# A change to a kernel

A Trainium2 kernel in raw Bass. Each change is traced through the code before it is run; then its result is given, and at the end why.

## The inputs

From the reference program:

~~~python
kernel_name = 'mk_flamingo_gated_d2_seqx_r8_4687a1'
~~~

The reference program's inputs, by name, type and shape:

~~~text
x: float32 [4, 256, 128]
ctx_1024: float32 [4, 512, 128]
g_xattn: float32 [2]
g_ffn: float32 [2]
L0_xattn_Wq: float32 [128, 128]
L0_xattn_bq: float32 [128]
L0_xattn_Wkv: float32 [256, 128]
L0_xattn_bkv: float32 [256]
L0_xattn_q_gamma: float32 [8]
L0_xattn_q_beta: float32 [8]
L0_xattn_k_gamma: float32 [8]
L0_xattn_k_beta: float32 [8]
L0_xattn_Wproj: float32 [128, 128]
L0_xattn_bproj: float32 [128]
L0_ffn_gate_w: float32 [8, 128]
L0_ffn_w_gate: float32 [512, 128]
L0_ffn_w_up: float32 [512, 128]
L0_ffn_w_down: float32 [128, 512]
L0_ffn_A1: float32 [8, 16, 128]
L0_ffn_B1: float32 [8, 512, 16]
L0_ffn_A3: float32 [8, 16, 128]
L0_ffn_B3: float32 [8, 512, 16]
L0_ffn_A2: float32 [8, 16, 512]
L0_ffn_B2: float32 [8, 128, 16]
L1_xattn_ln_m_g: float32 [128]
L1_xattn_ln_m_b: float32 [128]
L1_xattn_ln_l_g: float32 [128]
L1_xattn_ln_l_b: float32 [128]
L1_xattn_Wq: float32 [128, 1024]
L1_xattn_Wkv: float32 [128, 2048]
L1_xattn_Wout: float32 [1024, 128]
L1_ffn_gate_w: float32 [128, 8]
L1_ffn_gate_b: float32 [8]
L1_ffn_W1: float32 [8, 128, 512]
L1_ffn_b1: float32 [8, 512]
L1_ffn_W2: float32 [8, 512, 128]
L1_ffn_b2: float32 [8, 128]
~~~

## The kernel

This version passes the check below. Parts that the changes do not touch are left out, as marked.

~~~python
from contextlib import ExitStack
import concourse.bass as bass
from concourse import mybir
F32 = mybir.dt.float32
F32R = mybir.dt.float32r
BF16 = mybir.dt.bfloat16
I32 = mybir.dt.int32
U32 = mybir.dt.uint32
ALU = mybir.AluOpType
ACT = mybir.ActivationFunctionType
AX = mybir.AxisListType.X
P = 128
# ... lines 13 to 16 left out
class Signal:
    def __init__(self, sem, per_batch, before=0):
        self.sem, self.per_batch, self.before = sem, per_batch, before
    def after(self, b, k):
        return b * self.per_batch + (self.before + k)
def flamingo(nc, t_in, out):
    x_d, ctx_d = t_in["x"], t_in["ctx_1024"]
    B, NQ, D = x_d.shape
    NC_ = ctx_d.shape[1]
    TQ, TC = NQ // P, NC_ // P
    TK = TC + TQ
    NK = NC_ + NQ
    H = 16
    D0 = D // H
    D1 = t_in["L1_xattn_Wq"].shape[1] // H
    E, R = t_in["L0_ffn_A1"].shape[:2]
# ... lines 33 to 39 left out
    SK = 96
    G0 = (TC + TQ) * H
    NPAIR = H // 2
    QUAD = 4
# ... lines 44 to 48 left out
    KEYS_AT = (SBUF_END - 4 * H * NK) // 32 * 32
    assert D == P and E * R == P and NQ == 256 and NC_ == 512 and D1 == 64 and SR <= SK
    with ExitStack() as ctx:
# ... lines 52 to 54 left out
        def signal(name, per_batch=0, before=0):
            s = Signal(ctx.enter_context(nc.semaphore(name)), per_batch, before)
            signals[name] = s
            return s
# ... lines 59 to 71 left out
        wkv_h = sb("wkv_h", [P, 2, NPAIR, P], F32R)
        wkv_l = sb("wkv_l", [P, 2, NPAIR, P], F32R)
# ... lines 74 to 102 left out
        kv_h = sb("kv_h", [P, NK], F32R)
        kv_l = sb("kv_l", [P, NK], F32R)
        v0 = sb("v0", [P, TC, V0C])
        area_k = nc.alloc_sbuf_tensor_at("area_k", [P, H * NK], F32, offset=KEYS_AT)
        keys = nc.alloc_sbuf_tensor_at("keys", [P, H, NK], F32R, offset=KEYS_AT)
# ... lines 108 to 118 left out
        lg = sb("lg", [P, TQ, E])
# ... lines 120 to 131 left out
        o1 = area_o[:, :].rearrange("p (h q) -> p h q", h=NPAIR)
# ... lines 133 to 137 left out
        stack = area_k[:, 7680:7680 + G0 * SK // 2].bitcast(BF16).rearrange("p (g r) -> p g r", r=SK)
        kq = area_v[:, :].bitcast(BF16).rearrange("p (h n) -> p h n", h=H)
        v1 = area_v[:, :].rearrange("p (t n) -> p t n", t=TK)
        w2 = area_v[:, 0:FC * E * P].rearrange("p (c n) -> p c n", c=FC)
        p0 = area_p[:, 0:PR0 * TC * NQ].rearrange("p (s k q) -> p s k q", s=PR0, q=NQ)
        p1 = area_p[:, 0:PR1 * TK * NQ].rearrange("p (s n) -> p s n", s=PR1)
# ... lines 144 to 153 left out
        xm = area_p[:, 0:2048].rearrange("p (e q) -> p e q", e=E)
        hid1 = area_p[:, 2048:3072].rearrange("p (c q) -> p c q", c=FC)
        maskb = area_p[:, 3072:4096].bitcast(BF16).rearrange("p (t e d) -> p t e d", t=TQ, e=E)
        sel = area_p[:, 4096:5120].rearrange("p (e d) -> p e d", e=E)
        maskp = area_p[:, 5120:5376].rearrange("p (t n) -> p t n", t=TQ)
        maskT = area_p[:, 5376:5632]
        probT = area_p[:, 5632:5888]
# ... lines 161 to 165 left out
        gate0_raw = area_p[0:E, 3072:3072 + P]
        raw_q = area_p[:, 2048:3072].rearrange("p (n d) -> p n d", d=P)
        ps = ctx.enter_context(nc.psum_tensor("ps", [P, 8 * BANK], F32))
        def bank(i, n=1):
# ... lines 170 to 183 stand in the diff
        s_bias = signal("s_bias")
        s_raw = signal("s_raw")
        s_rawkv = signal("s_rawkv")
        s_small = signal("s_small")
        s_zero = signal("s_zero")
        s_const = signal("s_const")
        s_wT = signal("s_wT")
        s_wT_copied = signal("s_wT_copied")
        s_whigh = signal("s_whigh")
        s_wlow = signal("s_wlow")
# ... lines 194 to 198 left out
        s_out = signal("s_out", 16, before=1)
# ... lines 200 to 204 left out
        e_k = signal("e_k", NPAIR)
# ... lines 206 to 214 left out
        e_v = signal("e_v", TK)
        e_klat = signal("e_klat", 4)
        e_q = signal("e_q", NPAIR)
        e_max1 = signal("e_max1", H)
        e_st1 = signal("e_st1", 3 * H)
        e_pv1 = signal("e_pv1", NPAIR)
        e_den1 = signal("e_den1", NPAIR)
        e_y1 = signal("e_y1", 2)
        e_route1 = signal("e_route1", 5)
# ... lines 224 to 229 left out
        a_kH = signal("a_kH", NPAIR)
# ... lines 231 to 237 left out
        a_v = signal("a_v", TK)
        a_latH = signal("a_latH", 1)
        a_klat = signal("a_klat", 4)
        a_qH = signal("a_qH", NPAIR)
# ... lines 242 to 244 left out
        a_maskT = signal("a_maskT", 1)
# ... lines 246 to 248 left out
        d_cn = signal("d_cn", 1)
        d_cL = signal("d_cL", 1)
# ... lines 251 to 256 stand in the diff
        d_x = signal("d_x", 4, before=1)
        d_gap = signal("d_gap", 1)
# ... lines 259 to 265 left out
        d_qL = signal("d_qL", NPAIR)
        d_max1 = signal("d_max1", H)
        d_diag1 = signal("d_diag1", H)
        d_o1 = signal("d_o1", NPAIR)
# ... lines 270 to 272 left out
        d_xm = signal("d_xm", 2)
        g_cn = signal("g_cn", 1)
# ... lines 275 to 281 stand in the diff
        g_step = signal("g_step", 2 * (H - 2) + 1)
        g_ahead = signal("g_ahead", 1)
# ... lines 284 to 290 left out
        def _(sp):
# ... lines 292 to 297 left out
            raw_loads = [
# ... lines 299 to 306 left out
                (raw[:, W_B2, :].rearrange("p (e r) -> p e r", e=E), W["L0_ffn_B2"].rearrange("e d r -> d e r")),
                (gate0_raw, W["L0_ffn_gate_w"]),
            ]
            for c in range(FC):
                for to, name in ((W_B1, "L0_ffn_B1"), (W_B3, "L0_ffn_B3")):
                    raw_loads.append((raw[:, to + c, :].rearrange("p (e r) -> p e r", e=E),
# ... lines 313 to 320 left out
            small = [
# ... lines 322 to 327 left out
                (b1[0:E, :], W["L1_ffn_b1"]), (b2[0:E, :], W["L1_ffn_b2"]),
# ... lines 329 to 348 left out
            def batch(b, last):
                if not last:
# ... lines 351 to 353 left out
                sp.wait_ge(e_pv1.sem, e_pv1.after(b, NPAIR))
                for c in range(FC):
                    sp.dma_start(w2[:, c, :].rearrange("p (e d) -> p e d", e=E),
# ... lines 357 to 365 left out
        def _(pool):
            pool.memset(ident[:, :], 0.0).then_inc(s_const.sem, 1)
            pool.wait_ge(s_const.sem, 1)
            pool.affine_select(out=ident[:, :], in_=ident[:, :], compare_op=ALU.not_equal, fill=1.0, base=0,
                               pattern=[[-1, P]], channel_multiplier=1).then_inc(s_const.sem, 1)
            pool.memset(v0[:, :, :], 1.0)
            pool.memset(b1[:, :], 0.0)
            pool.memset(b2[:, :], 0.0).then_inc(s_zero.sem, 1)
            pool.memset(onesb[:, :], 1.0)
            pool.memset(onesf[:, :], 1.0)
            pool.iota(iota_col[:, :], [[1, P]], base=0, channel_multiplier=0, allow_small_or_imprecise_dtypes=True)
            pool.iota(iota_er[:, :, :], [[1, E], [0, R]], base=0, channel_multiplier=0,
                      allow_small_or_imprecise_dtypes=True)
            pool.iota(iota_ed[:, :, :], [[1, E], [0, P]], base=0, channel_multiplier=0,
# ... lines 380 to 384 left out
            def context_ahead(n):
                pool.wait_ge(d_cn.sem, d_cn.after(n, 1))
                pool.tensor_tensor(cn[:, :, :], cn[:, :, :],
                                   lnm_g[:, :].rearrange("p (o d) -> p o d", o=1).to_broadcast([P, TC, P]),
                                   ALU.mult).then_inc(g_ahead.sem, 1)
                pool.wait_ge(g_ahead.sem, g_ahead.after(n, 1))
                pool.tensor_tensor(cn[:, :, :], cn[:, :, :],
                                   lnm_b[:, :].rearrange("p (o d) -> p o d", o=1).to_broadcast([P, TC, P]),
                                   ALU.add).then_inc(g_cn.sem, 1)
            def pad_ahead():
                pool.memset(stack[:, :, SR:SK], 0.0).then_inc(g_pad.sem, 1)
            pool.wait_ge(s_bias.sem, 16 * BIAS_LOADS)
            context_ahead(0)
            pool.wait_ge(s_whigh.sem, 1)
            pool.tensor_tensor(wkv_l[:, 0, :, :], raw_kv[:, 0, :, :], wkv_h[:, 0, :, :],
                               ALU.subtract).then_inc(s_wlow.sem, 1)
            pad_ahead()
            pool.tensor_tensor(wkv_l[:, 1, :, :], raw_kv[:, 1, :, :], wkv_h[:, 1, :, :],
                               ALU.subtract).then_inc(s_wlow.sem, 1)
            pool.tensor_tensor(wq_l[:, :, :], raw_q, wq_h[:, :, :], ALU.subtract).then_inc(s_wlow.sem, 1)
            def batch(b, last):
# ... lines 406 to 414 left out
                for h in range(H - 2):
# ... lines 416 to 427 left out
                    if h == CN_HEAD and not last:
                        context_ahead(b + 1)
                if not last:
# ... lines 431 to 437 left out
        def _(act):
            def copy(to, of):
                return act.activation(to, of, ACT.Copy)
            def weights_out(n):
                act.wait_ge(s_wT.sem, n + 1)
# ... lines 443 to 448 stand in the diff
                copy(xT0[:, :], bank(0)[:, 0:NQ]).then_inc(a_xT0.sem, 1)
                act.wait_ge(e_ctxT.sem, e_ctxT.after(n, 1))
                copy(ctxT[:, :], bank(1)).then_inc(a_ctxT.sem, 1)
                act.wait_ge(e_cnT.sem, e_cnT.after(n, 1))
                copy(kv_h[:, 0:NC_], bank(2)).then_inc(a_cH.sem, 1)
            operands_ahead(0)
            act.wait_ge(s_rawkv.sem, 32)
            copy(wkv_h[:, :, :, :], raw_kv)
            copy(wq_h[:, :, :], raw_q).then_inc(s_whigh.sem, 1)
            for n in range(1, 8):
                weights_out(n)
            act.wait_ge(s_wT.sem, 9)
# ... lines 461 to 479 stand in the diff
                    for half in range(2):
# ... lines 481 to 488 stand in the diff
                        copy(o0[:, g, :], bank(6 + g % 2)[:, 0:NQ]).then_inc(a_o0.sem, 1)
                act.wait_ge(e_pv0.sem, e_pv0.after(b, NQUAD))
                copy(o0[:, NQUAD - 1, :], bank(6 + (NQUAD - 1) % 2)[:, 0:NQ]).then_inc(a_o0.sem, 1)
                def values_out(t):
                    act.wait_ge(e_v.sem, e_v.after(b, t + 1))
                    copy(v1[:, t, :], bank(V_BANK[t], 2)).then_inc(a_v.sem, 1)
                values_out(0)
                act.wait_ge(e_o0.sem, e_o0.after(b, 2))
                copy(o0_T, bank(2)[:, 0:NQ]).then_inc(a_oT.sem, 1)
# ... lines 498 to 500 left out
                copy(xT[:, :], bank(4)[:, 0:NQ]).then_inc(a_xT.sem, 1)
# ... lines 502 to 510 left out
                copy(zT, bank(6)[:, 0:NQ]).then_inc(a_zT.sem, 1)
                act.wait_ge(d_latT.sem, d_latT.after(b, 1))
                copy(kv_h[:, NC_:NK], latT).then_inc(a_latH.sem, 1)
                def keys_of_latents(r):
                    act.wait_ge(e_klat.sem, e_klat.after(b, r + 1))
                    src = bank(KLAT_BANK[r]).rearrange("p (n q) -> p n q", n=2)
                    copy(keys[0:D1, 4 * r:4 * r + 4:2, NC_:NK], src[0:D1, :, :])
                    copy(keys[D1:P, 4 * r + 1:4 * r + 4:2, NC_:NK], src[D1:P, :, :]).then_inc(a_klat.sem, 1)
                def q_high(m):
# ... lines 520 to 522 left out
                    for n in range(2):
                        for half in range(2):
                            ins = copy(q_h[half * D1:(half + 1) * D1, m % 2, n, :],
                                       q_bank(m)[n * D1:(n + 1) * D1, :])
# ... lines 527 to 535 left out
                for i in range(1, H + 1):
# ... lines 537 to 544 left out
                    if i % 2 == 0 and (i - 2) // 2 + 2 < NPAIR:
                        q_high((i - 2) // 2 + 2)
                if not last:
# ... lines 548 to 560 stand in the diff
                                   ACT.Gelu).then_inc(a_gelu.sem, 1)
            with act.Fori(0, B - 1) as b:
# ... lines 563 to 565 left out
        def _(dve):
# ... lines 567 to 573 left out
            def step(ins):
                count[own_signal[0]] += 1
                ins.then_inc(own_signal[0].sem, 1)
# ... lines 577 to 579 left out
            def own_first():
                own()
                c = 0 if own_signal[0] is d_step else 1
                step(dve.memset(scratch[:, c:c + 1], 0.0))
            def then(ins):
                step(ins)
                own()
            def rsqrt(vh, y, t, columns=True):
# ... lines 588 to 590 left out
                for _ in range(3):
                    if columns:
                        for c in range(y.shape[1]):
                            y_c = y[:, c:c + 1]
                            step(dve.scalar_tensor_tensor(out=t[:, c:c + 1], in0=y_c, scalar=y_c,
# ... lines 596 to 629 left out
            def tokens_ahead(n, part):
# ... lines 631 to 648 left out
                else:
                    normalise(xn0, x_in, TQ, moments0, y).then_inc(d_xn0.sem, 1)
                    normalise(cn, ctx_in, TC, moments0[:, TQ:TK, :], y[:, TQ:TK]).then_inc(d_cn.sem, 1)
                own_signal[:] = held
            def context_low_ahead(n):
                dve.wait_ge(a_cH.sem, a_cH.after(n, 1))
                dve.tensor_tensor(kv_l[:, 0:NC_], bank(2), kv_h[:, 0:NC_], ALU.subtract).then_inc(d_cL.sem, 1)
            def qkv_ahead(n):
# ... lines 657 to 665 left out
                for t in range(TC):
                    ins = dve.tensor_tensor(
                        v0[:, t, 0:H * V0W].rearrange("p (h d) -> p h d", h=H)[:, :, 0:D0],
                        kv_ps[:, t, 1, :].rearrange("p (h d) -> p h d", h=H),
                        bkv0[:, 1, :].rearrange("p (h d) -> p h d", h=H), ALU.add)
                    if t < TC - 1:
                        step(ins)
                ins.then_inc(d_qkv0.sem, 1)
                own_signal[:] = held
            def stack_ahead(n):
# ... lines 676 to 681 left out
                then(dve.tensor_tensor(qk, qk, groups(hsum), ALU.subtract))
# ... lines 683 to 692 left out
                then(dve.tensor_tensor(qk2, qk, parts[:, :, 0, :], ALU.subtract))
                then(dve.tensor_copy(parts[:, :, 1, :], qk2))
                then(dve.tensor_tensor(qk, qk2, parts[:, :, 1, :], ALU.subtract))
                then(dve.tensor_copy(parts[:, :, 2, :], qk))
                PW = NPART * D0
                for m in range(NPART):
                    step(dve.tensor_copy(stack[:, 0:TC * H, m * PW:(m + 1) * PW],
                                         parts[:, 0:TC * H, :, :].rearrange("p g s d -> p g (s d)")))
                for m in range(NPART):
                    ins = dve.tensor_copy(
                        stack[:, TC * H:G0, m * PW:(m + 1) * PW].rearrange("p g (s d) -> p g s d", s=NPART),
                        parts[:, TC * H:G0, m:m + 1, :].to_broadcast([P, TQ * H, NPART, D0]))
                    if m < NPART - 1:
                        step(ins)
# ... lines 707 to 740 stand in the diff
                        dve.wait_ge(g_diag0.sem, g_diag0.after(b, h - RM0 + 1))
# ... lines 742 to 749 stand in the diff
                for t in range(TQ):
                    ins = dve.tensor_tensor(o0_tok[:, t, :].rearrange("p (h d) -> p h d", h=H), o_ps[:, t, :, 0:D0],
                                            rden0[:, t, :].rearrange("p (h o) -> p h o", o=1)
                                            .to_broadcast([P, H, D0]), ALU.mult)
                    if t < TQ - 1:
                        step(ins)
# ... lines 756 to 766 left out
                step(dve.tensor_copy(lg[:, :, :].rearrange("p t e -> p (t e)"), bank(5)[:, 0:TQ * E]))
                def top8(of):
                    own_first()
                    for t in range(TQ):
                        step(dve.max(top[:, t, :], of[:, t, :]))
                    own_first()
                    for t in range(TQ):
                        step(dve.max_index(topi[:, t, :], top[:, t, :], of[:, t, :]))
                    own()
                    then(dve.tensor_copy(topf[:, :, :], topi[:, :, :]))
                top8(lg)
                dve.tensor_tensor(wsel[:, 0, :], top[:, :, 1], top[:, :, 0], ALU.subtract).then_inc(d_gap.sem, 1)
                for j in range(2):
                    for t in range(TQ):
                        ins = dve.tensor_scalar(exm[:, j, t, :], iota_er[:, :, :].rearrange("p e r -> p (e r)"),
                                                topf[:, t, j:j + 1], None, ALU.is_equal)
                        if (j, t) != (1, TQ - 1):
                            step(ins)
# ... lines 785 to 833 left out
                dve.tensor_tensor(kv_l[:, NC_:NK], latT, kv_h[:, NC_:NK], ALU.subtract).then_inc(d_latL.sem, 1)
                def keys_of_latents(r):
                    dve.wait_ge(a_klat.sem, a_klat.after(b, r + 1))
                    src = bank(KLAT_BANK[r]).rearrange("p (n q) -> p n q", n=2)
# ... lines 838 to 840 left out
                    dve.tensor_tensor(keys[0:D1, od, NC_:NK], src[D1:P, :, :], keys[D1:P, od, NC_:NK],
                                      ALU.subtract).then_inc(d_klat.sem, 1)
# ... lines 843 to 877 left out
                for i in range(1, H + 1):
# ... lines 879 to 882 left out
                    if i % 2 == 0 and i // 2 + 1 < NPAIR:
                        q_low(i // 2 + 1)
                    if i in (7, 9, 11) and not last:
                        tokens_ahead(b + 1, (i - 7) // 2)
                if not last:
                    context_low_ahead(b + 1)
                divide(NPAIR - 2)
                divide(NPAIR - 1)
                if not last:
# ... lines 892 to 898 left out
                then(dve.memset(probT, 0.0))
                dve.wait_ge(e_route1.sem, e_route1.after(b, 1))
                then(dve.tensor_scalar(probT[0:E, :], bank(2)[0:E, NQ:2 * NQ], gate1_b[:, :], None, ALU.add))
                then(dve.tensor_reduce(sm[:, 0:1], probT[0:E, :], AX, ALU.max))
                dve.tensor_scalar(sm[:, 1:2], sm[:, 0:1], -1.0, None, ALU.mult).then_inc(d_smax.sem, 1)
                dve.wait_ge(a_sm.sem, a_sm.after(b, 1))
# ... lines 905 to 911 stand in the diff
                                           iota_ed[:, :, :].rearrange("p e d -> p (e d)"), topf[:, t, 0:1], None,
                                           ALU.is_equal))
                for t in range(TQ):
                    ins = dve.tensor_scalar(maskp[:, t, :], iota_col[:, :], topf[:, t, 0:1], None, ALU.is_equal)
                    if t < TQ - 1:
                        step(ins)
                ins.then_inc(d_mask.sem, 1)
# ... lines 919 to 928 stand in the diff
                    then(dve.tensor_tensor(sel, bank((0, 6)[t], 2).rearrange("p (e d) -> p e d", e=E),
                                           maskp[:, t, 0:E].rearrange("p (e o) -> p e o", o=1)
                                           .to_broadcast([P, E, P]), ALU.mult))
# ... lines 932 to 940 left out
                assert count[d_step] == DVE_STEPS, count[d_step]
# ... lines 942 to 945 left out
        def _(pe):
            def mm(o, lhsT, rhs, start=True, stop=True):
                return pe.matmul(o, lhsT, rhs, start=start, stop=stop)
            def mm_split(o, lhs_hl, rhs_hl, start=True, stop=True):
                (lh, ll), (rh, rl) = lhs_hl, rhs_hl
                mm(o, lh, rh, start, False)
                mm(o, lh, rl, False, False)
                return mm(o, ll, rh, False, stop)
# ... lines 954 to 961 left out
            def transpose_tiles(o, of, tiles):
                for t in range(tiles):
                    ins = pe.transpose(tok(o, t), of[:, t, :], ident[:, :])
                return ins
            def transposes_ahead(n):
                pe.wait_ge(d_xn0.sem, d_xn0.after(n, 1))
# ... lines 968 to 975 stand in the diff
                    mm(tok(bank(3), t), tok(xT0, t), wt[:, W_Q0, :])
                pe.wait_ge(a_ctxT.sem, a_ctxT.after(n, 1))
                for t in range(TC):
                    ins = mm(bank(4, 2)[:, t * 2 * P:(t + 1) * 2 * P], tok(ctxT, t),
# ... lines 980 to 983 left out
            weights_in(0)
# ... lines 985 to 990 stand in the diff
            pe.wait_ge(s_wT_copied.sem, 7)
            pe.transpose(bank(6)[:, 0:E], gate0_raw, ident[0:E, 0:E]).then_inc(s_wT.sem, 1)
            pe.wait_ge(s_wT_copied.sem, 9)
# ... lines 994 to 1012 stand in the diff
                        o = bank(STACK_BANK[n % 4])[:, 0:384].bitcast(BF16)
                        for t in range(TK):
# ... lines 1015 to 1026 stand in the diff
                    for t in range(TQ):
                        ins = mm(bank(2 * (h % 2) + t), kq[0:SK, h, NC_ + t * P:NC_ + (t + 1) * P],
                                 kq[0:SK, h, 0:NC_])
                    ins.then_inc(e_max0.sem, 1)
                def scores0(h):
                    pe.wait_ge(g_diag0.sem, g_diag0.after(b, h + 1))
                    for half in range(2):
                        if h >= 1:
                            pe.wait_ge(a_exp0.sem, a_exp0.after(b, 2 * h - 1 + half))
                        for k in (2 * half, 2 * half + 1):
                            o = bank(4 + half)[:, k % 2 * NQ:(k % 2 + 1) * NQ]
                            mm(o, kq[0:SK, h, k * P:(k + 1) * P], kq[0:SK, h, NC_:NK], True, False)
                            ins = mm(o, onesb[:, :], diag[:, h % DG0, :, :].rearrange("p t q -> p (t q)"), False, True)
                        ins.then_inc(e_st0.sem, 1)
                def values0(g, half):
                    pe.wait_ge(a_exp0.sem, a_exp0.after(b, 2 * QUAD * (g + 1)))
                    if g >= 2:
                        pe.wait_ge(a_o0.sem, a_o0.after(b, g - 1))
                    for k in (2 * half, 2 * half + 1):
                        for j in range(QUAD):
                            h = QUAD * g + j
                            ins = mm(bank(6 + g % 2)[32 * j:32 * j + 32, 0:NQ], v0[:, k, h * V0W:h * V0W + 32],
# ... lines 1049 to 1051 left out
                def values_in(t, first):
                    for n in range(2):
                        ins = mm_split(bank(first + n), (tok(kv_h, t), tok(kv_l, t)),
# ... lines 1055 to 1071 stand in the diff
                values0(NQUAD - 1, 0)
                values0(NQUAD - 1, 1)
# ... lines 1074 to 1084 left out
                for t in range(TQ):
                    ins = mm(tok(bank(3), t), tok(o0_T, t), wt[:, W_PROJ, :])
# ... lines 1087 to 1089 left out
                pe.wait_ge(a_v.sem, a_v.after(b, 2))
                transpose_tiles(bank(4), xn, TQ).then_inc(e_xT.sem, 1)
                pe.wait_ge(a_xT.sem, a_xT.after(b, 1))
                for t in range(TQ):
                    ins = mm(bank(5)[:, t * E:(t + 1) * E], tok(xT, t), gate0[:, :])
                ins.then_inc(e_route0.sem, 1)
                for u, w in enumerate((W_A1, W_A3)):
                    ins = mm(bank(6)[:, u * NQ:(u + 1) * NQ], wt[:, w, :], xT[:, :])
# ... lines 1098 to 1106 left out
                pe.wait_ge(a_v.sem, a_v.after(b, TC))
# ... lines 1108 to 1118 left out
                for j in range(2):
                    pe.wait_ge(d_hid0.sem, d_hid0.after(b, 2 * j + 2))
                    for t in range(TQ):
                        for c in range(FC):
                            ins = mm(bank(4 + j)[:, t * 2 * P:(t + 1) * 2 * P], hid0[:, j, c, t * P:(t + 1) * P],
# ... lines 1124 to 1129 left out
                for t in range(TQ):
                    ins = mm(tok(bank(7), t), tok(zT, t), wt[:, W_B2, :])
# ... lines 1132 to 1135 left out
                lat = (kv_h[:, NC_:NK], kv_l[:, NC_:NK])
                def keys_of_latents(r):
                    for n in range(2):
                        ins = mm_split(bank(KLAT_BANK[r])[:, n * NQ:(n + 1) * NQ],
                                       (wkv_h[:, 0, 2 * r + n, :], wkv_l[:, 0, 2 * r + n, :]), lat)
                    ins.then_inc(e_klat.sem, 1)
                def project_q(m):
                    mm_split(q_bank(m), (wq_h[:, m, :], wq_l[:, m, :]), lat).then_inc(e_q.sem, 1)
                def max1(h):
                    pe.wait_ge(d_qL.sem, d_qL.after(b, h // 2 + 1))
                    if h >= 1:
                        pe.wait_ge(d_max1.sem, d_max1.after(b, h))
                    cuts = sorted({0, BANK, 2 * BANK, 3 * BANK, NK})
                    for lo, hi in zip(cuts, cuts[1:]):
                        t, k = lo // NK, lo % NK
                        ins = mm(bank(0, 3)[:, lo:hi], q_h[:, (h // 2) % 2, h % 2, t * P:(t + 1) * P],
                                 keys[:, h, k:k + hi - lo])
                    ins.then_inc(e_max1.sem, 1)
# ... lines 1154 to 1158 left out
                max1(0)
                pe.wait_ge(d_klat.sem, d_klat.after(b, 2))
# ... lines 1161 to 1173 stand in the diff
                            o = bank(3, 3)[:, k * NQ:(k + 1) * NQ]
                            mm(o, keys[:, h, k * P:(k + 1) * P], q_h[:, (h // 2) % 2, h % 2, :], True, False)
                            mm(o, keys[:, h, k * P:(k + 1) * P], q_l[:, (h // 2) % 2, h % 2, :], False, False)
                            ins = mm(o, onesb[:, :], diag[:, h % 2, :, :].rearrange("p t q -> p (t q)"), False, True)
                        ins.then_inc(e_st1.sem, 1)
                def values1(p):
                    pe.wait_ge(a_exp1.sem, a_exp1.after(b, 3 * (2 * p + 2)))
                    pe.wait_ge(d_qL.sem, d_qL.after(b, min(p + 2, NPAIR)))
                    if p >= 2:
                        pe.wait_ge(d_o1.sem, d_o1.after(b, p - 1))
                    for k in range(TK):
                        for j in range(2):
                            h = 2 * p + j
                            ins = mm(bank(6 + p % 2)[j * D1:(j + 1) * D1, 0:NQ], v1[:, k, h * D1:(h + 1) * D1],
                                     p1[:, h % PR1, k * NQ:(k + 1) * NQ], k == 0, k == TK - 1)
                    ins.then_inc(e_pv1.sem, 1)
                def sums1(p):
                    pe.wait_ge(d_qL.sem, d_qL.after(b, min(p + 4, NPAIR)))
                    if p < NPAIR - 1:
                        pe.wait_ge(g_sum.sem, g_sum.after(b, 2 * p + 2))
                        for j in range(2):
                            ins = mm(bank(6 + p % 2)[j * D1:(j + 1) * D1, NQ:2 * NQ], onesf[:, :], psum_1[:, j, :])
                    else:
                        for k in range(TK):
                            for j in range(2):
                                ins = mm(bank(6 + p % 2)[j * D1:(j + 1) * D1, NQ:2 * NQ], onesf[:, :],
# ... lines 1200 to 1212 stand in the diff
                        if p >= 1:
                            sums1(p - 1)
                        if p == NPAIR - 1:
# ... lines 1216 to 1219 left out
                    if i % 2 == 1 and 2 < (i + 3) // 2 < NPAIR:
                        project_q((i + 3) // 2)
                if not last:
                    qkv_ahead(b + 1)
                pe.wait_ge(d_max1.sem, d_max1.after(b, H))
                if not last:
                    pe.wait_ge(d_cL.sem, d_cL.after(b + 1, 1))
                for p in range(NPAIR):
                    pe.wait_ge(d_o1.sem, d_o1.after(b, p + 1))
                    ins = mm(bank(0)[:, 0:NQ], wout[:, p, :], o1[:, p, :], p == 0, p == NPAIR - 1)
# ... lines 1230 to 1235 stand in the diff
                mm(bank(2)[0:E, NQ:2 * NQ], gate1[:, :], xT[:, :]).then_inc(e_route1.sem, 1)
# ... lines 1237 to 1249 stand in the diff
                pe.wait_ge(d_xm.sem, d_xm.after(b, 2))
                for c in range(FC):
                    o = bank(2 + c // 2)[:, (c % 2) * NQ:(c % 2 + 1) * NQ]
                    for e in range(E):
                        mm(o, w1[:, e, c * P:(c + 1) * P], xm[:, e, :], e == 0, False)
                    ins = mm(o, b1[:, c * P:(c + 1) * P], maskT, False, True)
                    if c % 2 == 1:
                        ins.then_inc(e_pre1.sem, 1)
                for t in range(TQ):
# ... lines 1259 to 1264 stand in the diff
                            ins = mm(bank((0, 6)[t] + n), hid1[:, c, t * P:(t + 1) * P],
                                     w2[:, c, n * BANK:(n + 1) * BANK], c == 0, c == FC - 1)
# ... lines 1267 to 1296 left out
~~~

## The check

Each version is built for the chip and then run in the instruction-level simulator with its race detector on. The run must end, and the outputs must be finite and agree with the reference within bounds. A version can fail by a data race, a semaphore race, a deadlock, NaN or inf, wrong values, a read of memory that it has not written, or a refusal by the build. The simulator fills memory that was never written with NaN and refuses most reads of bytes that still belong to an earlier tile.

## Change 1, to the kernel above

~~~diff
--- before.py
+++ after.py
@@ -170,14 +170,11 @@
             return ps[:, i * BANK:(i + n) * BANK]
         def q_bank(m):
             return bank(6 + m)[:, 0:NQ] if m < 2 else bank(6 + (m - 1) % 2)[:, NQ:2 * NQ]
-        STACK_PAIR = 7680 // (2 * NK)
-        KEY_ORDER = [("stack", 0), ("stack", 1), ("keys", 0), ("keys", 1), ("stack", 2), ("stack", 3)]
-        for n in range(2, STACK_PAIR):
-            KEY_ORDER += [("keys", n), ("stack", 2 * n), ("stack", 2 * n + 1)]
-        KEY_ORDER += [("stack", h) for h in range(2 * STACK_PAIR, H)]
+        AHEAD_PAIRS, LOOP_PAIR, MAX_AHEAD = 2, 3, 3
+        KEY_ORDER = [("stack", h) for h in range(4)] + [("keys", 2)] + [("stack", h) for h in range(4, H)]
         CN_HEAD = H - 5
         STACK_BANK = (2, 3, 6, 7)
-        KEY_BANK = (0, 1, 4, 5, 0, 6, 7, 6)
+        KEY_BANK = (6, 7, 0, 6, 7, 6, 7, 7)
         V_BANK = (4, 6, 0, 2, 3, 4)
         KLAT_BANK = (3, 4, 5, 6)
         s_first = signal("s_first")
@@ -251,6 +248,7 @@
         d_qkv0 = signal("d_qkv0", 1)
         d_stack = signal("d_stack", 1)
         d_kL = signal("d_kL", NPAIR)
+        d_kLhalf = signal("d_kLhalf", NPAIR)
         d_kq = signal("d_kq", H // 2)
         d_max0 = signal("d_max0", H)
         d_o0 = signal("d_o0", 1)
@@ -275,7 +273,7 @@
         g_diag0 = signal("g_diag0", H)
         g_pad = signal("g_pad", 1)
         g_sum = signal("g_sum", H - 2, before=1)
-        DVE_STEPS, DVE_AHEAD_STEPS = 148, 67
+        DVE_STEPS, DVE_AHEAD_STEPS = 140, 67
         d_step = signal("d_step", DVE_STEPS)
         d_ahead = signal("d_ahead", DVE_AHEAD_STEPS)
         d_sel = signal("d_sel", 1, before=1)
@@ -443,6 +441,11 @@
                 k = min(4, NT - 4 * n)
                 copy(wt[:, 4 * n:4 * n + k, :].rearrange("p n d -> p (n d)"),
                      bank(6 + n % 2)[:, 0:k * P]).then_inc(s_wT_copied.sem, 1)
+            def keys_high(n, p):
+                act.wait_ge(e_k.sem, e_k.after(n, p + 1))
+                src = bank(KEY_BANK[p])
+                copy(keys[0:D1, 2 * p, 0:NC_], src[0:D1, :])
+                copy(keys[D1:P, 2 * p + 1, 0:NC_], src[D1:P, :]).then_inc(a_kH.sem, 1)
             weights_out(0)
             def operands_ahead(n):
                 act.wait_ge(e_xT0.sem, e_xT0.after(n, 1))
@@ -461,19 +464,16 @@
             copy(gate0[:, :], bank(6)[:, 0:E]).then_inc(s_wT_copied.sem, 1)
             act.wait_ge(s_small.sem, 16 * SMALL_LOADS)
             act.activation(gates[:, :], gates_raw[:, :], ACT.Tanh).then_inc(s_tanh.sem, 1)
+            for p in range(AHEAD_PAIRS):
+                keys_high(0, p)
             def batch(b, last):
-                def keys_high(p):
-                    act.wait_ge(e_k.sem, e_k.after(b, p + 1))
-                    src = bank(KEY_BANK[p])
-                    copy(keys[0:D1, 2 * p, 0:NC_], src[0:D1, :])
-                    copy(keys[D1:P, 2 * p + 1, 0:NC_], src[D1:P, :]).then_inc(a_kH.sem, 1)
                 for kind, n in KEY_ORDER:
                     if kind == "stack" and n % 2 == 0:
                         act.wait_ge(e_kq.sem, e_kq.after(b, n + 1))
                         copy(kq[0:SK, n, :],
                              bank(STACK_BANK[n % 4])[0:SK, 0:384].bitcast(BF16)).then_inc(a_kq.sem, 1)
                     if kind == "keys":
-                        keys_high(n)
+                        keys_high(b, n)
                 for h in range(H):
                     if h >= PR0:
                         act.wait_ge(e_pv0.sem, e_pv0.after(b, (h - PR0) // QUAD + 1))
@@ -481,8 +481,8 @@
                         act.wait_ge(e_st0.sem, e_st0.after(b, 2 * h + half + 1))
                         act.activation(p0[:, h % PR0, 2 * half:2 * half + 2, :].rearrange("p k q -> p (k q)"),
                                        bank(4 + half), ACT.Exp).then_inc(a_exp0.sem, 1)
-                    if STACK_PAIR + h < NPAIR:
-                        keys_high(STACK_PAIR + h)
+                    if LOOP_PAIR + h < NPAIR:
+                        keys_high(b, LOOP_PAIR + h)
                     if h % QUAD == 2 and h > QUAD:
                         g = h // QUAD - 1
                         act.wait_ge(e_pv0.sem, e_pv0.after(b, g + 1))
@@ -548,13 +548,16 @@
                     operands_ahead(b + 1)
                 act.wait_ge(e_y1.sem, e_y1.after(b, 1))
                 copy(yT, bank(0)[:, 0:NQ]).then_inc(a_yT.sem, 1)
+                if not last:
+                    for p in range(AHEAD_PAIRS):
+                        keys_high(b + 1, p)
                 act.wait_ge(e_xT.sem, e_xT.after(b, 3))
                 copy(xT[:, :], bank(2)[:, 0:NQ]).then_inc(a_xT.sem, 1)
                 act.wait_ge(d_smax.sem, d_smax.after(b, 1))
                 act.activation(probT[0:E, :], probT[0:E, :], ACT.Exp, bias=sm[:, 1:2],
                                accum_out=sm[:, 2:3]).then_inc(a_sm.sem, 1)
                 act.wait_ge(e_route1.sem, e_route1.after(b, 3))
-                copy(maskT, bank(5)[:, 0:NQ]).then_inc(a_maskT.sem, 1)
+                copy(maskT, bank(3)[:, NQ:2 * NQ]).then_inc(a_maskT.sem, 1)
                 for n in range(2):
                     act.wait_ge(e_pre1.sem, e_pre1.after(b, n + 1))
                     act.activation(hid1[:, 2 * n:2 * n + 2, :].rearrange("p c q -> p (c q)"), bank(2 + n),
@@ -707,34 +710,36 @@
                 ins.then_inc(d_stack.sem, 1)
                 assert count[d_ahead] == DVE_AHEAD_STEPS, count[d_ahead]
                 own_signal[:] = held
+            def keys_low(n, p):
+                dve.wait_ge(a_kH.sem, a_kH.after(n, p + 1))
+                src = bank(KEY_BANK[p])
+                dve.tensor_tensor(keys[D1:P, 2 * p, 0:NC_], src[0:D1, :], keys[0:D1, 2 * p, 0:NC_],
+                                       ALU.subtract).then_inc(d_kLhalf.sem, 1)
+                dve.tensor_tensor(keys[0:D1, 2 * p + 1, 0:NC_], src[D1:P, :], keys[D1:P, 2 * p + 1, 0:NC_],
+                                  ALU.subtract).then_inc(d_kL.sem, 1)
             for part in range(3):
                 tokens_ahead(0, part)
-            context_low_ahead(0)
             dve.wait_ge(s_bias.sem, 16 * BIAS_LOADS)
             dve.tensor_scalar(qg0[:, :], qg0[:, :], SCALE0, None, ALU.mult).then_inc(s_scaled.sem, 1)
             dve.tensor_scalar(qb0[:, :], qb0[:, :], SCALE0, None, ALU.mult).then_inc(s_scaled.sem, 1)
             dve.wait_ge(s_scaled.sem, 2)
             qkv_ahead(0)
+            context_low_ahead(0)
+            for p in range(AHEAD_PAIRS):
+                keys_low(0, p)
             stack_ahead(0)
             dve.wait_ge(s_small.sem, 16 * SMALL_LOADS)
             dve.wait_ge(s_tanh.sem, 1)
             def batch(b, last):
                 own_signal[:] = d_step, b
                 count[d_step] = 0
-                def keys_low(p):
-                    dve.wait_ge(a_kH.sem, a_kH.after(b, p + 1))
-                    src = bank(KEY_BANK[p])
-                    step(dve.tensor_tensor(keys[D1:P, 2 * p, 0:NC_], src[0:D1, :], keys[0:D1, 2 * p, 0:NC_],
-                                           ALU.subtract))
-                    dve.tensor_tensor(keys[0:D1, 2 * p + 1, 0:NC_], src[D1:P, :], keys[D1:P, 2 * p + 1, 0:NC_],
-                                      ALU.subtract).then_inc(d_kL.sem, 1)
                 for kind, n in KEY_ORDER:
                     if kind == "stack" and n % 2 == 1:
                         dve.wait_ge(e_kq.sem, e_kq.after(b, n + 1))
                         dve.tensor_copy(kq[0:SK, n, :],
                                         bank(STACK_BANK[n % 4])[0:SK, 0:384].bitcast(BF16)).then_inc(d_kq.sem, 1)
                     if kind == "keys":
-                        keys_low(n)
+                        keys_low(b, n)
                 for h in range(H):
                     dve.wait_ge(e_max0.sem, e_max0.after(b, h + 1))
                     if h >= RM0:
@@ -742,8 +747,8 @@
                     dve.tensor_reduce(rowmax[:, h % RM0, :],
                                       bank(2 * (h % 2), 2).rearrange("p (t k) -> p t k", t=TQ),
                                       AX, ALU.max).then_inc(d_max0.sem, 1)
-                    if h >= 2 and STACK_PAIR + h - 2 < NPAIR:
-                        keys_low(STACK_PAIR + h - 2)
+                    if h >= MAX_AHEAD and LOOP_PAIR + h - MAX_AHEAD < NPAIR:
+                        keys_low(b, LOOP_PAIR + h - MAX_AHEAD)
                 dve.wait_ge(e_o0.sem, e_o0.after(b, 1))
                 o_ps = bank(0, 2).rearrange("p (t h c) -> p t h c", t=TQ, h=H)
                 then(dve.reciprocal(rden0[:, :, :], o_ps[:, :, :, D0]))
@@ -905,7 +910,7 @@
                 then(dve.reciprocal(sm[:, 3:4], sm[:, 2:3]))
                 dve.tensor_scalar(probT[0:E, :], probT[0:E, :], sm[:, 3:4], None, ALU.mult).then_inc(d_prob.sem, 1)
                 dve.wait_ge(e_route1.sem, e_route1.after(b, 2))
-                step(dve.tensor_copy(lg[:, :, :], bank(4)[:, 0:NQ].rearrange("p (t n) -> p t n", t=TQ)[:, :, 0:E]))
+                step(dve.tensor_copy(lg[:, :, :], bank(3)[:, 0:NQ].rearrange("p (t n) -> p t n", t=TQ)[:, :, 0:E]))
                 top8(lg)
                 for t in range(TQ):
                     step(dve.tensor_scalar(maskb[:, t, :, :].rearrange("p e d -> p (e d)"),
@@ -919,10 +924,12 @@
                 for n in range(2):
                     dve.wait_ge(e_route1.sem, e_route1.after(b, 4 + n))
                     dve.tensor_tensor(xm[:, 4 * n:4 * n + 4, :],
-                                      bank((0, 6)[n], 2).rearrange("p (e q) -> p e q", e=4),
+                                      bank((0, 4)[n], 2).rearrange("p (e q) -> p e q", e=4),
                                       xT[:, :].rearrange("p (o q) -> p o q", o=1).to_broadcast([P, 4, NQ]),
                                       ALU.mult).then_inc(d_xm.sem, 1)
                 if not last:
+                    for p in range(AHEAD_PAIRS):
+                        keys_low(b + 1, p)
                     stack_ahead(b + 1)
                 for t in range(TQ):
                     dve.wait_ge(e_out1.sem, e_out1.after(b, t + 1))
@@ -968,8 +975,12 @@
                 transpose_tiles(bank(0), xn0, TQ).then_inc(e_xT0.sem, 1)
                 pe.wait_ge(s_ctx.sem, s_ctx.after(n, 16))
                 transpose_tiles(bank(1), ctx_in, TC).then_inc(e_ctxT.sem, 1)
+            def context_ahead(n):
                 pe.wait_ge(g_cn.sem, g_cn.after(n, 1))
                 transpose_tiles(bank(2), cn, TC).then_inc(e_cnT.sem, 1)
+            def project_keys(n, p):
+                mm_split(bank(KEY_BANK[p]), (wkv_h[:, 0, p, :], wkv_l[:, 0, p, :]),
+                         (kv_h[:, 0:NC_], kv_l[:, 0:NC_])).then_inc(e_k.sem, 1)
             def qkv_ahead(n):
                 pe.wait_ge(a_xT0.sem, a_xT0.after(n, 1))
                 for t in range(TQ):
@@ -985,6 +996,7 @@
             transposes_ahead(0)
             pe.wait_ge(s_wT_copied.sem, 1)
             qkv_ahead(0)
+            context_ahead(0)
             pe.wait_ge(s_raw.sem, 16 * RAW_LOADS)
             for n in range(1, 8):
                 weights_in(n)
@@ -994,19 +1006,20 @@
             pe.wait_ge(s_const.sem, 3)
             pe.wait_ge(s_wlow.sem, 3)
             pe.wait_ge(s_small.sem, 16 * SMALL_LOADS)
+            pe.wait_ge(d_cL.sem, d_cL.after(0, 1))
+            for p in range(AHEAD_PAIRS):
+                project_keys(0, p)
             def batch(b, last):
                 pe.wait_ge(d_cL.sem, d_cL.after(b, 1))
                 pe.wait_ge(d_stack.sem, d_stack.after(b, 1))
                 pe.wait_ge(g_pad.sem, g_pad.after(b, 1))
                 pe.wait_ge(d_qkv0.sem, d_qkv0.after(b, 1))
                 pe.wait_ge(d_sel.sem, d_sel.after(b, 0))
-                def project_keys(p):
-                    mm_split(bank(KEY_BANK[p]), (wkv_h[:, 0, p, :], wkv_l[:, 0, p, :]),
-                             (kv_h[:, 0:NC_], kv_l[:, 0:NC_])).then_inc(e_k.sem, 1)
                 for kind, n in KEY_ORDER:
                     if kind == "stack":
                         if n == 2:
                             pe.wait_ge(d_x.sem, d_x.after(b, 0))
+                            pe.wait_ge(d_kL.sem, d_kL.after(b, AHEAD_PAIRS))
                         if n >= 4:
                             done = a_kq if n % 2 == 0 else d_kq
                             pe.wait_ge(done.sem, done.after(b, n // 2 - 1))
@@ -1015,12 +1028,10 @@
                             ins = pe.transpose(o[0:SK, t * P:(t + 1) * P], stack[:, t * H + n, :], identb[:, :])
                         ins.then_inc(e_kq.sem, 1)
                     if kind == "keys":
-                        if n >= 4:
-                            pe.wait_ge(d_kL.sem, d_kL.after(b, n - 3))
-                        project_keys(n)
+                        project_keys(b, n)
                 pe.wait_ge(a_kq.sem, a_kq.after(b, H // 2))
                 pe.wait_ge(d_kq.sem, d_kq.after(b, H // 2))
-                pe.wait_ge(d_kL.sem, d_kL.after(b, STACK_PAIR))
+                pe.wait_ge(d_kL.sem, d_kL.after(b, LOOP_PAIR))
                 def max0(h):
                     if h >= 2:
                         pe.wait_ge(d_max0.sem, d_max0.after(b, h - 1))
@@ -1055,17 +1066,19 @@
                                        tuple(w[:, 1, 4 * n:4 * n + 4, :].rearrange("p n d -> p (n d)")
                                              for w in (wkv_h, wkv_l)))
                     ins.then_inc(e_v.sem, 1)
-                max0(0)
-                max0(1)
+                for h in range(MAX_AHEAD):
+                    max0(h)
                 for h in range(H):
                     scores0(h)
-                    if h + 2 < H:
-                        max0(h + 2)
-                    if STACK_PAIR + h < NPAIR:
-                        if STACK_PAIR + h == NPAIR - 1:
-                            pe.wait_ge(d_kL.sem, d_kL.after(b, NPAIR - 2))
-                        project_keys(STACK_PAIR + h)
+                    if h + MAX_AHEAD < H:
+                        max0(h + MAX_AHEAD)
+                    if LOOP_PAIR + h < NPAIR:
+                        if h >= 2:
+                            pe.wait_ge(d_kL.sem, d_kL.after(b, LOOP_PAIR + h - 1))
+                        project_keys(b, LOOP_PAIR + h)
                     if h == QUAD:
+                        pe.wait_ge(d_kL.sem, d_kL.after(b, LOOP_PAIR + 3))
+                    if h == 2 * QUAD:
                         pe.wait_ge(d_kL.sem, d_kL.after(b, NPAIR))
                     if h % QUAD <= 1 and h >= QUAD:
                         values0(h // QUAD - 1, h % QUAD)
@@ -1161,13 +1174,15 @@
                 values_in(TC, V_BANK[TC])
                 keys_of_latents(3)
                 project_q(1)
+                max1(1)
                 pe.wait_ge(d_klat.sem, d_klat.after(b, 3))
                 pe.wait_ge(a_v.sem, a_v.after(b, TC + 1))
                 values_in(TC + 1, V_BANK[TC + 1])
-                pe.wait_ge(a_v.sem, a_v.after(b, TK))
                 def scores1(h):
                     pe.wait_ge(d_diag1.sem, d_diag1.after(b, h + 1))
                     for n in range(3):
+                        if h == 0 and n == 1:
+                            pe.wait_ge(a_v.sem, a_v.after(b, TK))
                         if h >= 1:
                             pe.wait_ge(a_exp1.sem, a_exp1.after(b, 3 * h - 2 + n))
                         for k in (2 * n, 2 * n + 1):
@@ -1200,13 +1215,14 @@
                                          p1[:, (2 * p + j) % PR1, k * NQ:(k + 1) * NQ], k == 0, k == TK - 1)
                     ins.then_inc(e_den1.sem, 1)
                 for i in range(H + 2):
-                    if 1 <= i < H:
+                    if 2 <= i < H:
                         max1(i)
                     if 1 <= i <= H:
                         scores1(i - 1)
                     if i == H and not last:
                         pe.wait_ge(d_max1.sem, d_max1.after(b, H))
                         transposes_ahead(b + 1)
+                        context_ahead(b + 1)
                     if i % 2 == 1 and i >= 3:
                         p = (i - 3) // 2
                         values1(p)
@@ -1230,6 +1246,9 @@
                 ins.then_inc(e_y1.sem, 1)
                 pe.wait_ge(a_yT.sem, a_yT.after(b, 1))
                 transpose_tiles(bank(1), yT.rearrange("p (t d) -> p t d", t=TQ), TQ).then_inc(e_y1.sem, 1)
+                if not last:
+                    for p in range(AHEAD_PAIRS):
+                        project_keys(b + 1, p)
                 pe.wait_ge(d_xn.sem, d_xn.after(b, 3))
                 transpose_tiles(bank(2), xn, TQ).then_inc(e_xT.sem, 1)
                 pe.wait_ge(a_xT.sem, a_xT.after(b, 2))
@@ -1237,13 +1256,13 @@
                 pe.wait_ge(d_prob.sem, d_prob.after(b, 1))
                 if not last:
                     pe.wait_ge(d_qkv0.sem, d_qkv0.after(b + 1, 1))
-                transpose_tiles(bank(4), probT.rearrange("p (t d) -> p t d", t=TQ), TQ).then_inc(e_route1.sem, 1)
+                transpose_tiles(bank(3), probT.rearrange("p (t d) -> p t d", t=TQ), TQ).then_inc(e_route1.sem, 1)
                 pe.wait_ge(d_mask.sem, d_mask.after(b, 1))
-                transpose_tiles(bank(5), maskp, TQ).then_inc(e_route1.sem, 1)
+                transpose_tiles(bank(3)[:, NQ:2 * NQ], maskp, TQ).then_inc(e_route1.sem, 1)
                 for n in range(2):
                     for e in range(4):
                         for t in range(TQ):
-                            ins = mm(bank((0, 6)[n], 2)[:, e * NQ + t * P:e * NQ + (t + 1) * P],
+                            ins = mm(bank((0, 4)[n], 2)[:, e * NQ + t * P:e * NQ + (t + 1) * P],
                                      maskb[:, t, 4 * n + e, :], identb[:, :])
                     ins.then_inc(e_route1.sem, 1)
                 pe.wait_ge(a_maskT.sem, a_maskT.after(b, 1))
@@ -1259,6 +1278,8 @@
                     mm(bank(4 + t)[:, 0:P], maskT[:, t * P:(t + 1) * P], b2[:, :])
                 pe.wait_ge(s_w2.sem, s_w2.after(b, 16 * FC))
                 pe.wait_ge(a_gelu.sem, a_gelu.after(b, 2))
+                if not last:
+                    pe.wait_ge(d_kL.sem, d_kL.after(b + 1, AHEAD_PAIRS))
                 for t in range(TQ):
                     for n in range(2):
                         for c in range(FC):
~~~

### Trace

1. Hunks in order.
 - Constants: `AHEAD_PAIRS, LOOP_PAIR, MAX_AHEAD = 2, 3, 3`; KEY_ORDER holds stacks 0-15 with keys 2 after stack 3; `KEY_BANK = (6, 7, 0, 6, 7, 6, 7, 7)`.
 - New `d_kLhalf`; DVE_STEPS 148 to 140.
 - ACT: keys_high(n, p) moves out of batch; pairs 0, 1 run in the prologue and the previous tail; loop pairs start at 3; maskT is read from bank 3, second half.
 - DVE: keys_low(n, p) likewise, its first half on d_kLhalf; loop pairs sit at h >= 3; lg is read from bank 3; xm from banks (0, 4); keys_low(b + 1, 0..1) precedes stack_ahead.
 - PE: context_ahead is split off; pairs 0, 1 run ahead; d_kL waits are renumbered; max0 runs three ahead; max1(1) is earlier; the a_v wait moves into scores1(0); routing moves to banks 3 and 4-5; a d_kL wait guards the tail's last matmuls.

2. Step count. The old keys_low called `step` once per pair, 8 per batch. The new one calls none, and 148 - 8 = 140, as set. d_kL still gets one increment per pair, in the order 0, 1, 2, 3..7, so d_kL.after(b, k) means pairs 0..k-1 are out of PSUM on DVE. DVE waits a_kH first, so the ACT reads of those pairs are covered too.

3. Prologue. Do pairs 0 and 1 land in banks 6 and 7 while weights still sit there? weights_out gives 8 increments of s_wT_copied and the gate0 copy a ninth; PE has `pe.wait_ge(s_wT_copied.sem, 9)`. Then PE waits d_cL 1, which DVE sends after qkv_ahead(0). That needs ACT's ctxT copy and PE's qkv_ahead, both earlier on their queues. ACT reaches keys_high(0, p) after s_tanh. No cycle appears.

4. KEY_ORDER on PE. Stacks 0 and 1 use banks 2, 3. Stack 2 uses bank 6 and waits `d_kL.after(b, AHEAD_PAIRS)`, so pairs 0 and 1 have left banks 6 and 7. Pair 2 goes to bank 0, which no stack uses. max0(0) then overwrites bank 0, after `d_kL.after(b, LOOP_PAIR)` = 3. Closed by that wait.

5. max0 three ahead. Banks alternate 0-1 and 2-3; max0(2) waits d_max0 1, and in general h waits h - 1, so the reduce of h - 2 is done. DVE's reduce h needs only e_max0 h + 1. Sound.

6. Loop pairs by hand, p = 3 + h for h = 0..4, with the wait d_kL >= h + 2 when h >= 2:
 - h = 0: pair 3, bank 6; stacks all out by a_kq and d_kq.
 - h = 1: pair 4, bank 7; likewise.
 - h = 2: pair 5, bank 6, wait 4: pairs 0..3 out, so pair 3 has left bank 6.
 - h = 3: pair 6, bank 7, wait 5: pair 4 has left bank 7.
 - h = 4: pair 7, KEY_BANK[7] = 7, wait `LOOP_PAIR + h - 1` = 6: pairs 0..5 out. Bank 7's previous tenant is pair 6, which needs d_kL 7.
 In the old table pair 7 had bank 6 and pair 5 was its predecessor, so 6 sufficed; now it is one short.

7. Does another wait at h = 4 cover pair 6? PE runs scores0(4), then max0(7), then the projection.
 - scores0(4) waits g_diag0 5 (row maxima of heads 0..4) and a_exp0 7 and 8 (both exps of head 3). ACT runs keys_high(6) after the exps of head 3 (LOOP_PAIR + 3 = 6), so a_exp0 8 precedes those copies.
 - max0(7) waits d_max0 6: reduces 0..5 done. DVE runs keys_low(p) after reduce p (3 + h - 3 = h), so keys_low(6) follows reduce 6, beyond d_max0 6.
 - d_kL 6 comes from keys_low(5), before reduce 6 on the same queue.
 - project_keys itself waits on nothing.
 So once d_kL is 6, PE may start the pair 7 matmuls into bank 7 while DVE still has reduce 6 and then two subtracts from bank 7 ahead of it, and ACT may still be copying pair 6. Nothing orders them. The Trainium skill's PSUM page says that a TensorE write and an engine read of one bank and quadrant at the same time is a collision, which must be guarded by semaphore.

8. Is the overlap real in time? PE's remaining work after d_kL 6 is one wait and the matmuls; DVE must first do a full [P, 2, 512] reduction from PSUM. Pair 7 may therefore overwrite pair 6 before keys_low(6) reads it, which would also spoil the low parts of heads 12 and 13.

9. Can values0 help? values0(0) at h = 4 uses bank 6 after `d_kL.after(b, LOOP_PAIR + 3)` = 6: pair 5 has left. values0(1) at h = 8 uses bank 7 after d_kL 8. Both follow the pair 7 projection and do not protect it.

10. Deadlock? d_kL 6 needs reduce 5, hence max0(5), issued at h = 2, and exps of head 2. d_kL 8 at h = 8 needs max0(7), issued at h = 4. All are upstream; no cycle.

11. Stage 1. scores1(0) with n = 0 writes bank 3; values_in(TC + 1) fills banks 4 and 5 and waits a_v TC + 1, so bank 3 is already out. n = 1 waits a_v TK before bank 4. max1(1) writes banks 0-2 after d_max1 1. These close.

12. Tail. Pairs 0, 1 of b + 1 use banks 6, 7 after every d_o1. xm's second half uses banks 4-5 after d_qkv0(b + 1). lg leaves bank 3 before d_mask, which precedes the maskp transposes there; a_maskT precedes the pre-activations in bank 3. The last matmuls in bank 6 wait `d_kL.after(b + 1, AHEAD_PAIRS)`. These close. Whether hidden aliases touch the early keys cannot be told from the printed lines.

13. Weighing: the only fault found is pair 7 in bank 7 against unfinished reads of pair 6, in the first batch, with no ordering path. The race detector should meet it before any output comparison. Forecast: a data race on PSUM bank 7.

Verdict before the run: it fails with a data race (chance of passing: 4 in 100).

### Result

The version failed with a data race.

~~~text
RaceCondition: Single-core race (core 0)
WRITE(v0) without proper synchronization with prior op WRITE(v0) which is Pool instruction #8, but this WRITE is only synchronized with Pool instructions through #7.
Prior Instruction I-153 :  PL Memset out=[dt.float32@v0_set:[[668, 128], [1, 668]]] mode=Const constant=1065353216 
Current Instruction I-1774 : DVE TensorTensor out=[dt.float32@v0_set:[[668, 128], [9, 16], [1, 8]]] in=[dt.float32@ps_set+2176:[[4096, 128], [1, 128]], dt.float32@bkv0_set+128:[[256, 128], [1, 128]]] op=AluOpType.add  update:S[d_ahead]++1
~~~

## Trying a fix

The DVE add into `v0` in `qkv_ahead(0)` (I-1774) has no ordering after the Pool memset of `v0` (I-153, Pool instruction #8); its waits reach only Pool #7. Before, DVE ran `context_low_ahead(0)` first, and `a_cH`, `e_cnT` and `g_cn` led back to Pool work after that memset. The change moved that call behind `qkv_ahead(0)`, and PE's context transposes behind its own. DVE needs a wait on Pool: `s_zero` fits, since its increment rides on the later memset of `b2`, and the moved call keeps its place. A second ordering slip, in step 6 of the trace, is not in this message: pair 7 enters bank 7 at `d_kL` 6, though pair 6 needs 7. Moving pair 7 to bank 6 would collide with `values0(0)`, so the count is raised.

~~~diff
--- before.py
+++ after.py
@@ -724,4 +724,5 @@
             dve.tensor_scalar(qb0[:, :], qb0[:, :], SCALE0, None, ALU.mult).then_inc(s_scaled.sem, 1)
             dve.wait_ge(s_scaled.sem, 2)
+            dve.wait_ge(s_zero.sem, 1)
             qkv_ahead(0)
             context_low_ahead(0)
@@ -1075,5 +1076,5 @@
                     if LOOP_PAIR + h < NPAIR:
                         if h >= 2:
-                            pe.wait_ge(d_kL.sem, d_kL.after(b, LOOP_PAIR + h - 1))
+                            pe.wait_ge(d_kL.sem, d_kL.after(b, LOOP_PAIR + h - 1 + h // QUAD))
                         project_keys(b, LOOP_PAIR + h)
                     if h == QUAD:
~~~

The `s_zero` wait places the `v0` memset before DVE's add, and that Pool prefix waits only on its own `s_const`. At h = 4 the other wait becomes 7; it needs reduce 6, hence `max0(6)`, already issued at h = 3, so no printed cycle appears. No step count changes. The risk is a fault hidden until now, perhaps in the left-out order around the earlier `max1(1)` or in aliases of the early keys. A pass is likelier than not. Chance of passing: 73 in 100.

The patched version passed the check.

The run confirms that the patched version has no race on `v0`. Neither hunk was run alone, so the bank 7 wait is not proven by it, and nothing was run on a chip. The patch cures both orderings. DVE now also waits for the memsets of `b1` and `b2`. PE gives up projecting pair 7 ahead of reduce 6.

## Why change 1 failed

Before the change PE, too, met the `g_cn` wait ahead of its own `qkv_ahead(0)`, so the path through PE was ordered as well, given that DVE waits for the PE result that the add reads; that wait is in left-out lines of `qkv_ahead`. The memset of `v0` has no increment of its own. The rule is on the Trainium skill's architecture page: engines run in parallel, and unsynchronized access to one memory is a real hazard. A late memset would leave 1.0 in place of values. Whether a chip's timing would ever let it be that late is not run; the memset is issued early.

The trace in hindsight. The verdict, a failure by a data race, was right. It rested on another cause: the trace never tests `v0`. Step 1 omits the move of `context_low_ahead(0)`, and step 3 states the new order, "after qkv_ahead(0)", without listing the waits lost.

Step 13's "Forecast: a data race on PSUM bank 7" is false: the reported race is on `v0`, in the prologue, and no run shows the detector meeting the bank 7 fault.

Step 5 is false: "needs only e_max0 h + 1"; from `RM0` on, DVE also waits on `g_diag0`.

Steps 6 and 7 recount correctly: pair 7 waits for 6, while pair 6 in bank 7 needs 7. That second fault stands in the code but was not run alone. Step 7's reading of `g_diag0` rests on left-out Pool lines.

To carry over. When a call that waits is moved later on a queue, list what that wait also ordered: here a Pool memset without an increment was covered only through `g_cn`, by PE's own wait on it and by `e_cnT` and `a_cH` after it.
